# A change to a kernel

A Trainium2 kernel in raw Bass. Each change is traced through the code before it is run; then its result is given, and at the end why.

## The inputs

The reference program's inputs, by name, type and shape:

~~~text
x: float32 [16, 512, 64]
adj: float32 [16, 512, 512]
L1_gnn_W: float32 [64, 64]
L2_gnn_weight: float32 [4, 1, 64, 64]
L2_gnn_bias: float32 [1, 1, 64]
L3_gnn_weight: float32 [64, 64]
L3_gnn_bias: float32 [64]
~~~

## The kernel

This version passes the check below.

~~~python
import concourse.bass as bass
from concourse import mybir
from contextlib import ExitStack
F32 = mybir.dt.float32
F32R = mybir.dt.float32r
BF16 = mybir.dt.bfloat16
ALU = mybir.AluOpType
ACT = mybir.ActivationFunctionType
AX = mybir.AxisListType
SLOTS = 4
EPS = 1e-5
MEAN, LINEAR, CHEB0, XT, CHEB1, CHEB2, CONV = range(7)
STAGES = 7
NORMS = {MEAN: 0, LINEAR: 1, CHEB2: 2, CONV: 3}
OPERANDS = {MEAN: 0, LINEAR: 1, CHEB0: 2, CHEB1: 3, CHEB2: 4, CONV: 5}
FEEDS = {MEAN: LINEAR, LINEAR: CHEB0, CHEB0: CHEB1, CHEB1: CHEB2, CHEB2: CONV}
PARTS = {MEAN: 0, CHEB0: 1, CHEB1: 2, CHEB2: 3}
JOB_STEPS = [(s, g) for s in (LINEAR, CHEB0, CHEB1) for g in range(SLOTS)] \
    + [(CONV, 1), (CONV, 2), (CONV, 3), (MEAN, 0)]
SUM_STEPS = [(s, g) for s in (LINEAR, CHEB0, CHEB1, CHEB2) for g in range(SLOTS)]
def resnorm_kernel(nc, x, adj, w1, w2, b2, w3, b3, out):
    graphs, nodes, feat = x.shape
    P = 128
    tiles = nodes // P
    jobs = SLOTS * tiles
    groups = graphs // SLOTS
    steps = STAGES * SLOTS
    wide = 2 * feat
    assert wide == P and graphs % SLOTS == 0
    a_view = adj.rearrange("b (t p) m -> b p t m", p=P)
    x_view = x.rearrange("b (t p) f -> b p t f", p=P)
    out_view = out.rearrange("b (t p) f -> b p t f", p=P)
    ctx = ExitStack()
    with ctx:
        def sb(name, shape, dt=F32):
            return ctx.enter_context(nc.sbuf_tensor(name, shape, dt))
        def sem(name):
            return ctx.enter_context(nc.semaphore(name))
        a_rows = [sb(f"a_rows{g}", [P, tiles, nodes]) for g in range(SLOTS)]
        at_hi = sb("at_hi", [P, 2, SLOTS, tiles, nodes], F32R)
        at_lo = sb("at_lo", [P, 2, SLOTS, tiles, nodes], F32R)
        centred = [sb(f"centred{g}", [P, tiles, feat]) for g in range(SLOTS)]
        xf = [sb(f"xf{g}", [P, tiles, feat]) for g in range(SLOTS)]
        xb = [sb(f"xb{g}", [P, tiles, feat]) for g in range(SLOTS)]
        x_over_d = [sb(f"x_over_d{g}", [P, tiles, feat]) for g in range(SLOTS)]
        dx = [sb(f"dx{g}", [P, tiles, feat]) for g in range(SLOTS)]
        operand = [sb(f"operand{g}", [P, tiles, wide], F32R) for g in range(SLOTS)]
        y = [sb(f"y{g}", [P, tiles, feat]) for g in range(SLOTS)]
        part = sb("part", [P, tiles, feat])
        hi_plus_lo = sb("hi_plus_lo", [P, tiles, feat])
        square = sb("square", [P, tiles, feat + 1])
        pt_sb = [sb(f"pt_sb{r}", [P, nodes]) for r in range(2)]
        summed = sb("summed", [P, nodes], BF16)
        cols = SLOTS * tiles
        rowsum = sb("rowsum", [P, cols])
        clipped = sb("clipped", [P, cols])
        inv_deg = sb("inv_deg", [P, cols])
        inv_sum = sb("inv_sum", [P, cols])
        d = sb("d", [P, cols])
        inv_d = sb("inv_d", [P, cols])
        feat_sum = sb("feat_sum", [P, cols])
        var_eps = sb("var_eps", [P, cols])
        rstd = sb("rstd", [P, cols])
        minus_half = sb("minus_half", [P, cols])
        ident = sb("ident", [P, P])
        fold_m = {s: sb(f"fold_m{s}", [P, wide]) for s in OPERANDS if s != MEAN}
        fold_v0 = sb("fold_v0", [P, wide])
        w1_rows = sb("w1_rows", [feat, wide])
        w2_sb = sb("w2_sb", [P, 4, feat])
        b2_sb = sb("b2_sb", [P, 1, feat])
        b3_sb = sb("b3_sb", [P, 1, feat])
        w_sum = sb("w_sum", [P, 8])
        w_tmp = sb("w_tmp", [P, 2, feat])
        pt = [ctx.enter_context(nc.psum_tensor(f"pt{r}", [P, nodes], F32)) for r in range(2)]
        turned = [ctx.enter_context(nc.psum_tensor(f"turned{r}", [P, nodes], F32)) for r in range(2)]
        folded_banks = [ctx.enter_context(nc.psum_tensor(f"folded{g}", [P, nodes], F32))
                        for g in range(SLOTS)]
        folded = [bank[:, :].rearrange("p (t c) -> p t c", c=wide) for bank in folded_banks]
        first_banks = (turned[0], turned[1], folded_banks[2], folded_banks[3])
        a_loaded = [sem(f"a_loaded{g}") for g in range(SLOTS)]
        x_loaded = [sem(f"x_loaded{g}") for g in range(SLOTS)]
        xf_free = [sem(f"xf_free{g}") for g in range(SLOTS)]
        weights_loaded = sem("weights_loaded")
        turned_done = sem("turned_done")
        product_done = sem("product_done")
        fold_done = sem("fold_done")
        w1_turned = sem("w1_turned")
        at_hi_done = sem("at_hi_done")
        rows_summed = sem("rows_summed")
        pt_copied = sem("pt_copied")
        squared = sem("squared")
        hi_done = sem("hi_done")
        at_lo_done = sem("at_lo_done")
        feat_summed = sem("feat_summed")
        centred_done = sem("centred_done")
        halves_added = sem("halves_added")
        part_done = sem("part_done")
        y_done = sem("y_done")
        cheb_done = sem("cheb_done")
        variance_done = sem("variance_done")
        norm_done = sem("norm_done")
        dx_done = sem("dx_done")
        lo_done = sem("lo_done")
        clip_done = sem("clip_done")
        stats_done = sem("stats_done")
        w1_copied = sem("w1_copied")
        eyes_done = sem("eyes_done")
        setup_done = sem("setup_done")
        ident_started = sem("ident_started")
        ident_done = sem("ident_done")
        rstd_done = sem("rstd_done")
        biased_done = sem("biased_done")
        over_d_done = sem("over_d_done")
        d_done = sem("d_done")
        inv_d_done = sem("inv_d_done")
        def step_count(i, s, g):
            return i * steps + s * SLOTS + g + 1
        def norm_count(i, s, g):
            return i * (len(NORMS) * SLOTS) + NORMS[s] * SLOTS + g + 1
        def operand_count(i, s, g):
            return i * (len(OPERANDS) * SLOTS) + OPERANDS[s] * SLOTS + g + 1
        def part_count(i, s, g):
            return i * (len(PARTS) * SLOTS) + PARTS[s] * SLOTS + g + 1
        def cheb_count(i, s, g):
            return i * (2 * SLOTS) + (s == CHEB1) * SLOTS + g + 1
        def biased_count(i, s, g):
            return i * (2 * SLOTS) + (s == CHEB2) * SLOTS + g + 1
        def slot_count(i, g):
            return i * SLOTS + g + 1
        def job_count(i, job):
            return i * jobs + job + 1
        def cols_of(t, g):
            return t[:, g * tiles:(g + 1) * tiles]
        def by_row(t, g):
            return cols_of(t, g).unsqueeze(2).broadcast_to([P, tiles, feat])
        def steps_of(i, last_group):
            own = [(i, s, g) for s in range(LINEAR, STAGES) for g in range(SLOTS)]
            return own if last_group else own + [(i + 1, MEAN, g) for g in range(SLOTS)]
        def job_at(s, g, last_group, carriers=JOB_STEPS):
            if last_group or (s, g) not in carriers:
                return None
            return carriers.index((s, g))
        EYES = (CHEB0, CHEB1, CHEB2)
        SETUP_STEPS = 19
        block = ctx.enter_context(nc.Block())
        @block.sync
        def _(sp):
            def load_a(p, g):
                sp.dma_start(a_rows[g][:, :, :], a_view[p * SLOTS + g]).then_inc(a_loaded[g], 16)
            def load_x(p, g):
                sp.dma_start(centred[g][:, :, :], x_view[p * SLOTS + g]).then_inc(x_loaded[g], 16)
            def reload_a(p, slots=range(SLOTS)):
                for g in slots:
                    sp.wait_ge(turned_done, job_count(p - 1, g * tiles + tiles - 1))
                    sp.wait_ge(rows_summed, job_count(p - 1, g * tiles + tiles - 1))
                    load_a(p, g)
            def reload_x(p):
                for g in range(SLOTS):
                    sp.wait_ge(y_done, norm_count(p - 1, MEAN, g))
                    load_x(p, g)
            def store(i, slots=range(SLOTS)):
                for g in slots:
                    sp.wait_ge(norm_done, norm_count(i, CONV, g))
                    sp.dma_start(out_view[i * SLOTS + g], xf[g][:, :, :]).then_inc(xf_free[g], 16)
            sp.dma_start(w1_rows[:, 0:feat], w1).then_inc(weights_loaded, 16)
            sp.dma_start(w1_rows[:, feat:wide], w1).then_inc(weights_loaded, 16)
            for half in (0, feat):
                sp.dma_start(w2_sb[half:half + feat, :, :],
                              w2.rearrange("k o c d -> c (k o) d")).then_inc(weights_loaded, 16)
                sp.dma_start(fold_m[CONV][half:half + feat, 0:feat], w3).then_inc(weights_loaded, 16)
            sp.dma_start(b2_sb[:, 0, :], b2[0, 0, :].partition_broadcast(P)).then_inc(weights_loaded, 16)
            sp.dma_start(b3_sb[:, 0, :], b3.partition_broadcast(P)).then_inc(weights_loaded, 16)
            for g in range(SLOTS):
                load_x(0, g)
                load_a(0, g)
            reload_a(1)
            with sp.Fori(0, groups - 2) as i:
                reload_x(i + 1)
                reload_a(i + 2, range(SLOTS - 1))
                store(i, range(SLOTS - 1))
                reload_a(i + 2, (SLOTS - 1,))
                store(i, (SLOTS - 1,))
            reload_x(groups - 1)
            store(groups - 2)
            store(groups - 1)
            for g in range(SLOTS):
                sp.wait_ge(xf_free[g], 16 * groups + 16)
        @block.tensor
        def _(pe):
            def turn(p, job, banks=turned):
                g, c = job // tiles, job % tiles
                bank = banks[job % len(banks)]
                if c == 0:
                    pe.wait_ge(a_loaded[g], 16 * p + 16)
                if not isinstance(p, int) or job >= len(banks):
                    pe.wait_ge(at_lo_done, job_count(p, job) - len(banks))
                for t in range(tiles):
                    last = nc.tensor.transpose(bank[:, t * P:(t + 1) * P],
                                               a_rows[g][:, t, c * P:(c + 1) * P], ident[:, :])
                last.then_inc(turned_done, 1)
            def product(i, s, g):
                r = g % 2
                if not isinstance(i, int) or s != MEAN or g >= 2:
                    pe.wait_ge(pt_copied, step_count(i, s, g) - 2)
                if s == XT:
                    pe.wait_ge(over_d_done, slot_count(i, g))
                    for u in range(tiles // 2):
                        last = nc.tensor.transpose(pt[r][:, u * P:(u + 1) * P],
                                                   x_over_d[g][:, 2 * u:2 * u + 2, :], ident[:, :])
                    last.then_inc(product_done, 1)
                    return
                if s == MEAN:
                    pe.wait_ge(at_lo_done, job_count(i, g * tiles + tiles - 1))
                pe.wait_ge(lo_done, operand_count(i, s, g))
                for c in range(tiles):
                    for a in (at_hi, at_lo):
                        last = nc.tensor.matmul(pt[r][:, :], operand[g][:, c, :], a[:, i % 2, g, c, :],
                                                start=(c == 0 and a is at_hi),
                                                stop=(c == tiles - 1 and a is at_lo))
                last.then_inc(product_done, 1)
            def fold(i, s, g):
                r = g % 2
                pe.wait_ge(pt_copied, step_count(i, s, g))
                if (s, g) == (LINEAR, 0):
                    pe.wait_ge(setup_done, SETUP_STEPS)
                    pe.wait_ge(eyes_done, len(EYES))
                if s == XT:
                    pe.wait_ge(part_done, part_count(i, CHEB0, g))
                    for u in range(tiles // 2):
                        last = nc.tensor.matmul(folded[g][:, 2 * u:2 * u + 2, feat:wide],
                                                pt_sb[r][:, u * P:(u + 1) * P], fold_v0[:, :],
                                                start=False, stop=False, skip_group_check=True)
                    last.then_inc(fold_done, 1)
                    return
                for t in range(tiles):
                    if s == MEAN:
                        last = nc.tensor.transpose(folded[g][:, t, :], pt_sb[r][:, t * P:(t + 1) * P],
                                                   ident[:, :])
                        continue
                    last = nc.tensor.matmul(folded[g][:, t, :], pt_sb[r][:, t * P:(t + 1) * P],
                                            fold_m[s][:, :],
                                            start=(t == 0 and s not in (CHEB1, CHEB2)),
                                            stop=(t == tiles - 1), skip_group_check=True)
                last.then_inc(fold_done, 1)
            def turn_slot(g):
                for c in range(tiles):
                    turn(0, g * tiles + c, first_banks)
            pe.wait_ge(ident_done, 1)
            pe.wait_ge(weights_loaded, 16 * 8)
            nc.tensor.transpose(pt[1][:, 0:feat], w1_rows[:, :], ident[0:feat, 0:feat]).then_inc(w1_turned, 1)
            turn_slot(0)
            turn_slot(1)
            product(0, MEAN, 0)
            fold(0, MEAN, 0)
            turn_slot(2)
            pe.wait_ge(w1_copied, 1)
            product(0, MEAN, 1)
            fold(0, MEAN, 1)
            turn_slot(3)
            product(0, MEAN, 2)
            product(0, MEAN, 3)
            fold(0, MEAN, 2)
            def group(i, last_group):
                before = (i, MEAN, SLOTS - 1)
                for step in steps_of(i, last_group):
                    product(*step)
                    job = job_at(*step[1:], last_group)
                    if job is not None:
                        turn(i + 1, job)
                    fold(*before)
                    before = step
                if last_group:
                    fold(*before)
            with pe.Fori(0, groups - 1) as i:
                group(i, False)
            group(groups - 1, True)
        @block.scalar
        def _(act):
            def turned_hi(p, job, banks=turned):
                g, c = job // tiles, job % tiles
                act.wait_ge(turned_done, job_count(p, job))
                nc.scalar.activation(at_hi[:, p % 2, g, c, :], banks[job % len(banks)][:, :],
                                     ACT.Copy).then_inc(at_hi_done, 1)
            def sum_rows(p, job):
                g, t = job // tiles, job % tiles
                if t == 0:
                    act.wait_ge(a_loaded[g], 16 * p + 16)
                if g == 0 and t == 0 and not isinstance(p, int):
                    act.wait_ge(stats_done, p * SLOTS)
                    act.wait_ge(inv_d_done, p * SLOTS)
                if not (isinstance(p, int) and p == 0 and job == 0):
                    act.wait_ge(rows_summed, job_count(p, job) - 1)
                nc.scalar.activation(summed[:, :], a_rows[g][:, t, :], ACT.Copy,
                                     accum_out=rowsum[:, job:job + 1]).then_inc(rows_summed, 1)
            def copy_pt(i, s, g):
                r = g % 2
                act.wait_ge(product_done, step_count(i, s, g))
                if not isinstance(i, int) or s != MEAN or g >= 2:
                    act.wait_ge(fold_done, step_count(i, s, g) - 2)
                n = nodes if s != XT else tiles // 2 * P
                nc.scalar.activation(pt_sb[r][:, 0:n], pt[r][:, 0:n], ACT.Copy).then_inc(pt_copied, 1)
            def square_y(i, s, g):
                act.wait_ge(y_done, norm_count(i, s, g))
                nc.scalar.activation(square[:, :, 0:feat], y[g][:, :, :], ACT.Square,
                                     scale=feat ** -0.5).then_inc(squared, 1)
            def hi_first(p, g):
                act.wait_ge(centred_done, slot_count(p, g))
                if not isinstance(p, int):
                    act.wait_ge(product_done, step_count(p - 1, CONV, g))
                nc.scalar.activation(operand[g][:, :, 0:feat], centred[g][:, :, :],
                                     ACT.Copy).then_inc(hi_done, 1)
            def hi(i, s, g):
                if s == LINEAR:
                    act.wait_ge(dx_done, slot_count(i, g))
                    src = dx[g]
                elif s in (CHEB0, CHEB1):
                    act.wait_ge(cheb_done, cheb_count(i, s, g))
                    src = xf[g]
                else:
                    act.wait_ge(norm_done, norm_count(i, s, g))
                    src = xf[g]
                act.wait_ge(product_done, step_count(i, s, g))
                nc.scalar.activation(operand[g][:, :, 0:feat], src[:, :, :], ACT.Copy).then_inc(hi_done, 1)
            def hi_slot(g):
                hi_first(0, g)
                for c in range(tiles):
                    turned_hi(0, g * tiles + c, first_banks)
            def sum_slot(g, rows=range(tiles)):
                for t in rows:
                    sum_rows(0, g * tiles + t)
            hi_slot(0)
            sum_slot(0)
            hi_slot(1)
            copy_pt(0, MEAN, 0)
            sum_slot(1)
            hi_slot(2)
            square_y(0, MEAN, 0)
            copy_pt(0, MEAN, 1)
            sum_slot(2, (0, 1))
            hi_slot(3)
            hi(0, MEAN, 0)
            sum_slot(2, (2, 3))
            copy_pt(0, MEAN, 2)
            square_y(0, MEAN, 1)
            sum_slot(3, (0, 1))
            copy_pt(0, MEAN, 3)
            hi(0, MEAN, 1)
            sum_slot(3, (2, 3))
            square_y(0, MEAN, 2)
            def group(i, last_group):
                steps_now = steps_of(i, last_group)
                def incoming(n):
                    copy_pt(*steps_now[n])
                    job = job_at(*steps_now[n][1:], last_group)
                    if job is not None:
                        turned_hi(i + 1, job)
                incoming(0)
                square_y(i, MEAN, SLOTS - 1)
                hi(i, MEAN, SLOTS - 2)
                incoming(1)
                before = (i, MEAN, SLOTS - 1)
                for n, step in enumerate(steps_now if last_group else steps_now[:-1]):
                    _, s, g = step
                    if s in NORMS:
                        square_y(*step)
                    if before[1] in FEEDS:
                        hi(*before)
                    if s == CONV and not last_group:
                        hi_first(i + 1, g)
                    job = job_at(s, g, last_group, SUM_STEPS)
                    if job is not None:
                        sum_rows(i + 1, job)
                    if n + 2 < len(steps_now):
                        incoming(n + 2)
                    before = step
            with act.Fori(0, groups - 1) as i:
                group(i, False)
            group(groups - 1, True)
        @block.vector
        def _(dve):
            count = [0]
            def setup(ins):
                count[0] += 1
                ins.then_inc(setup_done, 1)
                dve.wait_ge(setup_done, count[0])
            def sum_feat(p, g):
                dve.wait_ge(x_loaded[g], 16 * p + 16)
                nc.vector.tensor_reduce(cols_of(feat_sum, g), centred[g][:, :, :], AX.X, ALU.add)\
                    .then_inc(feat_summed, 1)
            def centre(p, g):
                dve.wait_ge(feat_summed, slot_count(p, g))
                nc.vector.scalar_tensor_tensor(centred[g][:, :, :], by_row(feat_sum, g), -1.0 / feat,
                                               centred[g][:, :, :], ALU.mult, ALU.add)\
                    .then_inc(centred_done, 1)
            def lo_first(p, g):
                dve.wait_ge(hi_done, operand_count(p, MEAN, g))
                nc.vector.tensor_tensor(operand[g][:, :, feat:wide], centred[g][:, :, :],
                                        operand[g][:, :, 0:feat].bitcast(F32), ALU.subtract)\
                    .then_inc(lo_done, 1)
            def turned_lo(p, job, banks=turned):
                g, c = job // tiles, job % tiles
                dve.wait_ge(at_hi_done, job_count(p, job))
                nc.vector.tensor_tensor(at_lo[:, p % 2, g, c, :], banks[job % len(banks)][:, :],
                                        at_hi[:, p % 2, g, c, :].bitcast(F32), ALU.subtract)\
                    .then_inc(at_lo_done, 1)
            def invert(p, g):
                dve.wait_ge(rows_summed, job_count(p, g * tiles + tiles - 1))
                nc.vector.tensor_scalar(cols_of(clipped, g), cols_of(rowsum, g), 1.0, None, ALU.max)\
                    .then_inc(clip_done, 1)
                nc.vector.reciprocal(cols_of(inv_sum, g), cols_of(rowsum, g))
                dve.wait_ge(clip_done, slot_count(p, g))
                nc.vector.reciprocal(cols_of(inv_deg, g), cols_of(clipped, g)).then_inc(stats_done, 1)
            def scale_fold(i, s, g):
                if (s, g) == (CHEB2, 0):
                    dve.wait_ge(cheb_done, cheb_count(i, CHEB1, SLOTS - 1))
                elif s == CHEB1 or s == CHEB0 and g > 0:
                    dve.wait_ge(cheb_done, cheb_count(i, s, g) - 1)
                elif s in (MEAN, CHEB2) and g > 0:
                    dve.wait_ge(y_done, norm_count(i, s, g) - 1)
                dve.wait_ge(fold_done, step_count(i, s, g))
                if s == MEAN:
                    nc.vector.tensor_reduce(hi_plus_lo[:, :, :],
                                            folded[g].rearrange("p t (h f) -> p t f h", h=2), AX.X,
                                            ALU.add).then_inc(halves_added, 1)
                elif s in (CHEB0, CHEB1):
                    factor = -1.0 if s == CHEB0 else -2.0
                    nc.vector.scalar_tensor_tensor(part[:, :, :], folded[g][:, :, 0:feat], factor,
                                                   by_row(inv_sum, g), ALU.mult, ALU.mult)\
                        .then_inc(part_done, 1)
                elif s == CHEB2:
                    nc.vector.scalar_tensor_tensor(part[:, :, :], folded[g][:, :, feat:wide], -1.0,
                                                   by_row(d, g), ALU.mult, ALU.mult).then_inc(part_done, 1)
            def add_residual(i, s, g):
                if s == MEAN:
                    dve.wait_ge(halves_added, slot_count(i, g))
                    dve.wait_ge(stats_done, slot_count(i, g))
                    nc.vector.tensor_tensor(part[:, :, :], hi_plus_lo[:, :, :], by_row(inv_deg, g),
                                            ALU.mult).then_inc(part_done, 1)
                if s in PARTS:
                    dve.wait_ge(part_done, part_count(i, s, g))
                if s in (CHEB0, CHEB1):
                    if s == CHEB0:
                        dve.wait_ge(biased_done, biased_count(i, LINEAR, g))
                        dve.wait_ge(over_d_done, slot_count(i, g))
                    nc.vector.tensor_tensor(xf[g][:, :, :], part[:, :, :], dx[g][:, :, :], ALU.add)\
                        .then_inc(cheb_done, 1)
                    return
                if s == CONV:
                    dve.wait_ge(biased_done, biased_count(i, CHEB2, g))
                own = part[:, :, :] if s in PARTS else folded[g][:, :, 0:feat]
                residual = {MEAN: centred, LINEAR: xf, CHEB2: xb, CONV: xb}[s][g]
                nc.vector.tensor_tensor(y[g][:, :, :], own, residual[:, :, :], ALU.add)\
                    .then_inc(y_done, 1)
            def read_fold(i, s, g):
                scale_fold(i, s, g)
                add_residual(i, s, g)
            def sum_squares(i, s, g):
                dve.wait_ge(squared, norm_count(i, s, g))
                nc.vector.tensor_reduce(cols_of(var_eps, g), square[:, :, :], AX.X, ALU.add)\
                    .then_inc(variance_done, 1)
            def normalise(i, s, g):
                dve.wait_ge(rstd_done, norm_count(i, s, g))
                if s == MEAN:
                    dve.wait_ge(xf_free[g], 16 * i + 16)
                nc.vector.tensor_tensor(xf[g][:, :, :], y[g][:, :, :], by_row(rstd, g), ALU.mult)\
                    .then_inc(norm_done, 1)
                if s == LINEAR:
                    dve.wait_ge(norm_done, norm_count(i, s, g))
                    dve.wait_ge(d_done, slot_count(i, g))
                    nc.vector.tensor_tensor(dx[g][:, :, :], xf[g][:, :, :], by_row(d, g), ALU.mult)\
                        .then_inc(dx_done, 1)
            def lo(i, s, g):
                dve.wait_ge(hi_done, operand_count(i, FEEDS[s], g))
                src = dx[g] if s == LINEAR else xf[g]
                nc.vector.tensor_tensor(operand[g][:, :, feat:wide], src[:, :, :],
                                        operand[g][:, :, 0:feat].bitcast(F32), ALU.subtract)\
                    .then_inc(lo_done, 1)
            for g in range(SLOTS):
                nc.vector.memset(xf[g][:, 0, 0:1], 0.0).then_inc(xf_free[g], 16)
            setup(nc.vector.memset(minus_half[:, :], -0.5))
            setup(nc.vector.memset(square[:, :, feat:feat + 1], EPS))
            for s in (LINEAR, CONV):
                setup(nc.vector.memset(fold_m[s][:, feat:wide], 0.0))
            setup(nc.vector.memset(fold_v0[:, :], 0.0))
            dve.wait_ge(ident_done, 1)
            for s in EYES:
                nc.vector.tensor_tensor(fold_m[s][:, 0:feat], ident[:, 0:feat], ident[:, feat:wide],
                                        ALU.add).then_inc(eyes_done, 1)
            sum_feat(0, 0)
            centre(0, 0)
            dve.wait_ge(weights_loaded, 16 * 8)
            w1_t = fold_m[LINEAR][:, 0:feat]
            dve.wait_ge(w1_turned, 1)
            nc.vector.tensor_copy(w1_t, pt[1][:, 0:feat]).then_inc(w1_copied, 1)
            dve.wait_ge(w1_copied, 1)
            w3_c = fold_m[CONV][:, 0:feat]
            nc.vector.tensor_reduce(w_sum[:, 0:4], w2_sb[:, :, :], AX.X, ALU.add)
            nc.vector.tensor_reduce(w_sum[:, 4:5], w1_t, AX.X, ALU.add)
            nc.vector.tensor_reduce(w_sum[:, 5:6], w3_c, AX.X, ALU.add)
            nc.vector.tensor_reduce(w_sum[:, 6:7], b2_sb[:, 0, :], AX.X, ALU.add)
            setup(nc.vector.tensor_reduce(w_sum[:, 7:8], b3_sb[:, 0, :], AX.X, ALU.add))
            setup(nc.vector.scalar_tensor_tensor(w2_sb[:, :, :], w_sum[:, 0:4].unsqueeze(2).broadcast_to([P, 4, feat]),
                                                 -1.0 / feat, w2_sb[:, :, :], ALU.mult, ALU.add))
            for n, w in enumerate((w1_t, w3_c, b2_sb[:, 0, :], b3_sb[:, 0, :])):
                setup(nc.vector.scalar_tensor_tensor(w, w_sum[:, 4 + n:5 + n].broadcast_to([P, feat]),
                                                     -1.0 / feat, w, ALU.mult, ALU.add))
            w_k = [w2_sb[:, k, :] for k in range(4)]
            v1, v2, v3 = (fold_m[s][:, feat:wide] for s in (CHEB0, CHEB1, CHEB2))
            setup(nc.vector.tensor_scalar(v3, w_k[3], 2.0, None, ALU.mult))
            setup(nc.vector.scalar_tensor_tensor(v2, w_k[3], 2.0, w_k[2], ALU.mult, ALU.add))
            setup(nc.vector.tensor_scalar(v2, v2, 2.0, None, ALU.mult))
            setup(nc.vector.scalar_tensor_tensor(w_tmp[:, 0, :], w_k[3], 3.0, w_k[1], ALU.mult, ALU.add))
            setup(nc.vector.scalar_tensor_tensor(v1, w_k[2], 2.0, w_tmp[:, 0, :], ALU.mult, ALU.add))
            setup(nc.vector.tensor_tensor(w_tmp[:, 0, :], w_k[0], w_k[1], ALU.add))
            setup(nc.vector.tensor_tensor(w_tmp[:, 1, :], w_k[2], w_k[3], ALU.add))
            for h in range(2):
                rows = slice(h * feat, (h + 1) * feat)
                ins = nc.vector.scalar_tensor_tensor(fold_v0[rows, rows], w_tmp[rows, 0, :], -1.0,
                                                     w_tmp[rows, 1, :], ALU.mult, ALU.subtract)
            setup(ins)
            assert count[0] == SETUP_STEPS, count[0]
            def split_first(g, columns=range(tiles)):
                for c in columns:
                    turned_lo(0, g * tiles + c, first_banks)
            lo_first(0, 0)
            split_first(0)
            sum_feat(0, 1)
            centre(0, 1)
            invert(0, 0)
            lo_first(0, 1)
            split_first(1)
            sum_feat(0, 2)
            centre(0, 2)
            read_fold(0, MEAN, 0)
            lo_first(0, 2)
            split_first(2)
            sum_feat(0, 3)
            centre(0, 3)
            sum_squares(0, MEAN, 0)
            invert(0, 1)
            lo_first(0, 3)
            split_first(3, (0, 1))
            normalise(0, MEAN, 0)
            split_first(3, (2, 3))
            lo(0, MEAN, 0)
            read_fold(0, MEAN, 1)
            invert(0, 2)
            sum_squares(0, MEAN, 1)
            read_fold(0, MEAN, 2)
            normalise(0, MEAN, 1)
            lo(0, MEAN, 1)
            sum_squares(0, MEAN, 2)
            invert(0, 3)
            read_fold(0, MEAN, 3)
            normalise(0, MEAN, 2)
            sum_squares(0, MEAN, 3)
            lo(0, MEAN, 2)
            def group(i, last_group):
                steps_now = steps_of(i, last_group)
                def split_job(n):
                    if n < len(steps_now):
                        job = job_at(*steps_now[n][1:], last_group)
                        if job is not None:
                            turned_lo(i + 1, job)
                split_job(0)
                before = (i, MEAN, SLOTS - 1)
                for n, step in enumerate(steps_now):
                    _, s, g = step
                    if before[1] == CONV and not last_group:
                        lo_first(i + 1, before[2])
                    if s in PARTS:
                        scale_fold(*step)
                        if before[1] in NORMS:
                            normalise(*before)
                        add_residual(*step)
                    else:
                        if s != XT:
                            read_fold(*step)
                        if before[1] in NORMS:
                            normalise(*before)
                    if s in NORMS:
                        sum_squares(*step)
                    if before[1] in FEEDS:
                        lo(*before)
                    split_job(n + 1)
                    if s == XT and not last_group:
                        sum_feat(i + 1, g)
                        centre(i + 1, g)
                    if s == CONV and not last_group:
                        invert(i + 1, g)
                    before = step
                if last_group:
                    normalise(*before)
            with dve.Fori(0, groups - 1) as i:
                group(i, False)
            group(groups - 1, True)
        @block.gpsimd
        def _(pool):
            nc.gpsimd.memset(ident[:, :], 0.0).then_inc(ident_started, 1)
            pool.wait_ge(ident_started, 1)
            nc.gpsimd.affine_select(out=ident[:, :], in_=ident[:, :], compare_op=ALU.not_equal, fill=1.0,
                                    base=0, pattern=[[-1, P]], channel_multiplier=1).then_inc(ident_done, 1)
            def root(p, g):
                pool.wait_ge(rows_summed, job_count(p, g * tiles + tiles - 1))
                if not isinstance(p, int):
                    pool.wait_ge(part_done, part_count(p - 1, CHEB2, g))
                nc.gpsimd.tensor_tensor(cols_of(d, g), cols_of(rowsum, g), cols_of(minus_half, g),
                                        ALU.pow).then_inc(d_done, 1)
                pool.wait_ge(d_done, slot_count(p, g))
                nc.gpsimd.tensor_tensor(cols_of(inv_d, g), cols_of(rowsum, g), cols_of(d, g),
                                        ALU.mult).then_inc(inv_d_done, 1)
            def root_var(i, s, g):
                pool.wait_ge(variance_done, norm_count(i, s, g))
                nc.gpsimd.tensor_tensor(cols_of(rstd, g), cols_of(var_eps, g), cols_of(minus_half, g),
                                        ALU.pow).then_inc(rstd_done, 1)
            def add_bias(i, s, g):
                bias = b2_sb if s == LINEAR else b3_sb
                if (s, g) == (LINEAR, 0):
                    pool.wait_ge(setup_done, SETUP_STEPS)
                pool.wait_ge(norm_done, norm_count(i, s, g))
                nc.gpsimd.tensor_tensor(xb[g][:, :, :], xf[g][:, :, :], bias[:, :, :].broadcast_to([P, tiles, feat]),
                                        ALU.add).then_inc(biased_done, 1)
            def over_d(i, g):
                pool.wait_ge(norm_done, norm_count(i, LINEAR, g))
                pool.wait_ge(inv_d_done, slot_count(i, g))
                nc.gpsimd.tensor_tensor(x_over_d[g][:, :, :], xf[g][:, :, :], by_row(inv_d, g), ALU.mult)\
                    .then_inc(over_d_done, 1)
            pool.wait_ge(setup_done, 2)
            root(0, 0)
            root(0, 1)
            root_var(0, MEAN, 0)
            root(0, 2)
            root_var(0, MEAN, 1)
            root_var(0, MEAN, 2)
            root_var(0, MEAN, 3)
            root(0, 3)
            def group(i, last_group):
                before = (i, MEAN, SLOTS - 1)
                for step in steps_of(i, last_group):
                    _, s, g = step
                    if before[1] == LINEAR:
                        over_d(i, before[2])
                    if before[1] in (LINEAR, CHEB2):
                        add_bias(*before)
                    if s in NORMS:
                        root_var(*step)
                    if s == CONV and not last_group:
                        root(i + 1, g)
                    before = step
            with pool.Fori(0, groups - 1) as i:
                group(i, False)
            group(groups - 1, True)
_INS = ['x', 'adj', 'L1_gnn_W', 'L2_gnn_weight', 'L2_gnn_bias', 'L3_gnn_weight', 'L3_gnn_bias']
_OUTS = [((16, 512, 64), 'float32')]
def kernel(**inputs):
    import numpy as _np
    import concourse.bacc as _bacc
    from concourse import mybir as _mybir
    from concourse.bass_utils import run_bass_kernel_spmd as _run
    nc = _bacc.Bacc("TRN2", target_bir_lowering=False, num_devices=1)
    arrays, args = {}, []
    for name in _INS:
        a = _np.ascontiguousarray(inputs[name])
        arrays[f"in_{name}_dram"] = a
        args.append(nc.dram_tensor(f"in_{name}_dram", a.shape, _mybir.dt.from_np(a.dtype), kind="ExternalInput").ap())
    for i, (shape, dtype) in enumerate(_OUTS):
        dt = _mybir.dt.from_np(_np.dtype(dtype))
        args.append(nc.dram_tensor(f"out_{i}_dram", shape, dt, kind="ExternalOutput").ap())
    resnorm_kernel(nc, *args)
    r = _run(nc, [arrays], core_ids=[0])
    got = tuple(r.results[0][f"out_{i}_dram"] for i in range(len(_OUTS)))
    return got[0]
~~~

## The check

Each version is built for the chip and then run in the instruction-level simulator with its race detector on. The run must end, and the outputs must be finite and agree with the reference within bounds. A version can fail by a data race, a semaphore race, a deadlock, NaN or inf, wrong values, a read of memory that it has not written, or a refusal by the build. The simulator fills memory that was never written with NaN and refuses most reads of bytes that still belong to an earlier tile.

## Change 1, to the kernel above

~~~diff
--- before.py
+++ after.py
@@ -9,22 +9,24 @@
 AX = mybir.AxisListType
 SLOTS = 4
 EPS = 1e-5
-MEAN, LINEAR, CHEB0, XT, CHEB1, CHEB2, CONV = range(7)
-STAGES = 7
-NORMS = {MEAN: 0, LINEAR: 1, CHEB2: 2, CONV: 3}
-OPERANDS = {MEAN: 0, LINEAR: 1, CHEB0: 2, CHEB1: 3, CHEB2: 4, CONV: 5}
+MEAN, LINEAR, CHEB0, XT, CHEB1, CHEB2, CONV = STAGES = range(7)
+NORMS = (MEAN, LINEAR, CHEB2, CONV)
+PARTS = (MEAN, CHEB0, CHEB1, CHEB2)
+HANDS_ON = (MEAN, LINEAR, CHEB0, CHEB1, CHEB2, CONV)
 FEEDS = {MEAN: LINEAR, LINEAR: CHEB0, CHEB0: CHEB1, CHEB1: CHEB2, CHEB2: CONV}
-PARTS = {MEAN: 0, CHEB0: 1, CHEB1: 2, CHEB2: 3}
-JOB_STEPS = [(s, g) for s in (LINEAR, CHEB0, CHEB1) for g in range(SLOTS)] \
-    + [(CONV, 1), (CONV, 2), (CONV, 3), (MEAN, 0)]
-SUM_STEPS = [(s, g) for s in (LINEAR, CHEB0, CHEB1, CHEB2) for g in range(SLOTS)]
+PASS = [(LINEAR, g) for g in range(SLOTS)] \
+    + [(CHEB0, 0), (CHEB0, 1), (XT, 0), (CHEB0, 2), (XT, 1), (CHEB0, 3), (XT, 2), (XT, 3)] \
+    + [(CHEB1, g) for g in range(SLOTS)] + [(CHEB2, g) for g in range(SLOTS)] \
+    + [(CONV, 0), (CONV, 1), (CONV, 2), (MEAN, 0), (CONV, 3), (MEAN, 1), (MEAN, 2), (MEAN, 3)]
+LAST_PASS = [step for step in PASS if step[0] != MEAN]
+JOB_STEPS = [step for step in PASS if step[0] in (LINEAR, CHEB0, CHEB1, CONV)]
+SUM_STEPS = [step for step in PASS if step[0] in (LINEAR, CHEB0, CHEB1, CHEB2)]
 def resnorm_kernel(nc, x, adj, w1, w2, b2, w3, b3, out):
     graphs, nodes, feat = x.shape
     P = 128
     tiles = nodes // P
     jobs = SLOTS * tiles
     groups = graphs // SLOTS
-    steps = STAGES * SLOTS
     wide = 2 * feat
     assert wide == P and graphs % SLOTS == 0
     a_view = adj.rearrange("b (t p) m -> b p t m", p=P)
@@ -63,7 +65,7 @@
         rstd = sb("rstd", [P, cols])
         minus_half = sb("minus_half", [P, cols])
         ident = sb("ident", [P, P])
-        fold_m = {s: sb(f"fold_m{s}", [P, wide]) for s in OPERANDS if s != MEAN}
+        fold_m = {s: sb(f"fold_m{s}", [P, wide]) for s in HANDS_ON if s != MEAN}
         fold_v0 = sb("fold_v0", [P, wide])
         w1_rows = sb("w1_rows", [feat, wide])
         w2_sb = sb("w2_sb", [P, 4, feat])
@@ -113,14 +115,31 @@
         over_d_done = sem("over_d_done")
         d_done = sem("d_done")
         inv_d_done = sem("inv_d_done")
+        def is_first_mean(i, s):
+            return s == MEAN and isinstance(i, int) and i == 0
+        def pass_of(i, s):
+            at = i - 1 if s == MEAN else i
+            return at, LAST_PASS if isinstance(at, int) and at == groups - 1 else PASS
+        def count_in_order(i, s, g, stages, first=SLOTS):
+            if is_first_mean(i, s):
+                return first - SLOTS + g + 1
+            at, order = pass_of(i, s)
+            index = [step for step in order if step[0] in stages].index((s, g))
+            return at * sum(step[0] in stages for step in PASS) + first + index + 1
         def step_count(i, s, g):
-            return i * steps + s * SLOTS + g + 1
+            return count_in_order(i, s, g, STAGES)
+        def bank_of(i, s, g):
+            return g % 2 if is_first_mean(i, s) else pass_of(i, s)[1].index((s, g)) % 2
         def norm_count(i, s, g):
-            return i * (len(NORMS) * SLOTS) + NORMS[s] * SLOTS + g + 1
+            return count_in_order(i, s, g, NORMS)
+        def part_count(i, s, g):
+            return count_in_order(i, s, g, PARTS)
+        def handed_count(i, s, g):
+            return count_in_order(i, s, g, HANDS_ON, first=2 * SLOTS)
         def operand_count(i, s, g):
-            return i * (len(OPERANDS) * SLOTS) + OPERANDS[s] * SLOTS + g + 1
-        def part_count(i, s, g):
-            return i * (len(PARTS) * SLOTS) + PARTS[s] * SLOTS + g + 1
+            if s != MEAN:
+                return handed_count(i, {FEEDS[of]: of for of in FEEDS}[s], g)
+            return g + 1 if is_first_mean(i, s) else handed_count(i - 1, CONV, g)
         def cheb_count(i, s, g):
             return i * (2 * SLOTS) + (s == CHEB1) * SLOTS + g + 1
         def biased_count(i, s, g):
@@ -134,8 +153,7 @@
         def by_row(t, g):
             return cols_of(t, g).unsqueeze(2).broadcast_to([P, tiles, feat])
         def steps_of(i, last_group):
-            own = [(i, s, g) for s in range(LINEAR, STAGES) for g in range(SLOTS)]
-            return own if last_group else own + [(i + 1, MEAN, g) for g in range(SLOTS)]
+            return [(i + 1 if s == MEAN else i, s, g) for s, g in (LAST_PASS if last_group else PASS)]
         def job_at(s, g, last_group, carriers=JOB_STEPS):
             if last_group or (s, g) not in carriers:
                 return None
@@ -155,8 +173,8 @@
                     sp.wait_ge(rows_summed, job_count(p - 1, g * tiles + tiles - 1))
                     load_a(p, g)
             def reload_x(p):
+                sp.wait_ge(y_done, norm_count(p - 1, MEAN, SLOTS - 1))
                 for g in range(SLOTS):
-                    sp.wait_ge(y_done, norm_count(p - 1, MEAN, g))
                     load_x(p, g)
             def store(i, slots=range(SLOTS)):
                 for g in slots:
@@ -199,7 +217,7 @@
                                                a_rows[g][:, t, c * P:(c + 1) * P], ident[:, :])
                 last.then_inc(turned_done, 1)
             def product(i, s, g):
-                r = g % 2
+                r = bank_of(i, s, g)
                 if not isinstance(i, int) or s != MEAN or g >= 2:
                     pe.wait_ge(pt_copied, step_count(i, s, g) - 2)
                 if s == XT:
@@ -219,7 +237,7 @@
                                                 stop=(c == tiles - 1 and a is at_lo))
                 last.then_inc(product_done, 1)
             def fold(i, s, g):
-                r = g % 2
+                r = bank_of(i, s, g)
                 pe.wait_ge(pt_copied, step_count(i, s, g))
                 if (s, g) == (LINEAR, 0):
                     pe.wait_ge(setup_done, SETUP_STEPS)
@@ -293,7 +311,7 @@
                 nc.scalar.activation(summed[:, :], a_rows[g][:, t, :], ACT.Copy,
                                      accum_out=rowsum[:, job:job + 1]).then_inc(rows_summed, 1)
             def copy_pt(i, s, g):
-                r = g % 2
+                r = bank_of(i, s, g)
                 act.wait_ge(product_done, step_count(i, s, g))
                 if not isinstance(i, int) or s != MEAN or g >= 2:
                     act.wait_ge(fold_done, step_count(i, s, g) - 2)
@@ -355,23 +373,25 @@
                     if job is not None:
                         turned_hi(i + 1, job)
                 incoming(0)
+                hi(i, MEAN, SLOTS - 2)
                 square_y(i, MEAN, SLOTS - 1)
-                hi(i, MEAN, SLOTS - 2)
                 incoming(1)
                 before = (i, MEAN, SLOTS - 1)
                 for n, step in enumerate(steps_now if last_group else steps_now[:-1]):
                     _, s, g = step
-                    if s in NORMS:
+                    if s in NORMS and s not in PARTS:
                         square_y(*step)
                     if before[1] in FEEDS:
                         hi(*before)
+                    if s in NORMS and s in PARTS:
+                        square_y(*step)
                     if s == CONV and not last_group:
                         hi_first(i + 1, g)
+                    if n + 2 < len(steps_now):
+                        incoming(n + 2)
                     job = job_at(s, g, last_group, SUM_STEPS)
                     if job is not None:
                         sum_rows(i + 1, job)
-                    if n + 2 < len(steps_now):
-                        incoming(n + 2)
                     before = step
             with act.Fori(0, groups - 1) as i:
                 group(i, False)
@@ -403,20 +423,24 @@
                 nc.vector.tensor_tensor(at_lo[:, p % 2, g, c, :], banks[job % len(banks)][:, :],
                                         at_hi[:, p % 2, g, c, :].bitcast(F32), ALU.subtract)\
                     .then_inc(at_lo_done, 1)
-            def invert(p, g):
-                dve.wait_ge(rows_summed, job_count(p, g * tiles + tiles - 1))
-                nc.vector.tensor_scalar(cols_of(clipped, g), cols_of(rowsum, g), 1.0, None, ALU.max)\
-                    .then_inc(clip_done, 1)
-                nc.vector.reciprocal(cols_of(inv_sum, g), cols_of(rowsum, g))
-                dve.wait_ge(clip_done, slot_count(p, g))
-                nc.vector.reciprocal(cols_of(inv_deg, g), cols_of(clipped, g)).then_inc(stats_done, 1)
+            def invert(p, slots):
+                first, last = slots[0], slots[-1]
+                own = slice(first * tiles, (last + 1) * tiles)
+                dve.wait_ge(rows_summed, job_count(p, last * tiles + tiles - 1))
+                nc.vector.tensor_scalar(clipped[:, own], rowsum[:, own], 1.0, None, ALU.max)\
+                    .then_inc(clip_done, len(slots))
+                nc.vector.reciprocal(inv_sum[:, own], rowsum[:, own])
+                dve.wait_ge(clip_done, slot_count(p, last))
+                nc.vector.reciprocal(inv_deg[:, own], clipped[:, own]).then_inc(stats_done, len(slots))
             def scale_fold(i, s, g):
-                if (s, g) == (CHEB2, 0):
-                    dve.wait_ge(cheb_done, cheb_count(i, CHEB1, SLOTS - 1))
-                elif s == CHEB1 or s == CHEB0 and g > 0:
-                    dve.wait_ge(cheb_done, cheb_count(i, s, g) - 1)
-                elif s in (MEAN, CHEB2) and g > 0:
-                    dve.wait_ge(y_done, norm_count(i, s, g) - 1)
+                if s == MEAN and g > 0:
+                    dve.wait_ge(y_done, norm_count(i, MEAN, g - 1))
+                elif s in (CHEB0, CHEB1, CHEB2) and (s, g) != (CHEB0, 0):
+                    of, slot = (s, g - 1) if g > 0 else (s - 1 if s == CHEB2 else CHEB0, SLOTS - 1)
+                    if of == CHEB2:
+                        dve.wait_ge(y_done, norm_count(i, of, slot))
+                    else:
+                        dve.wait_ge(cheb_done, cheb_count(i, of, slot))
                 dve.wait_ge(fold_done, step_count(i, s, g))
                 if s == MEAN:
                     nc.vector.tensor_reduce(hi_plus_lo[:, :, :],
@@ -470,7 +494,7 @@
                     nc.vector.tensor_tensor(dx[g][:, :, :], xf[g][:, :, :], by_row(d, g), ALU.mult)\
                         .then_inc(dx_done, 1)
             def lo(i, s, g):
-                dve.wait_ge(hi_done, operand_count(i, FEEDS[s], g))
+                dve.wait_ge(hi_done, handed_count(i, s, g))
                 src = dx[g] if s == LINEAR else xf[g]
                 nc.vector.tensor_tensor(operand[g][:, :, feat:wide], src[:, :, :],
                                         operand[g][:, :, 0:feat].bitcast(F32), ALU.subtract)\
@@ -526,7 +550,7 @@
             split_first(0)
             sum_feat(0, 1)
             centre(0, 1)
-            invert(0, 0)
+            invert(0, (0,))
             lo_first(0, 1)
             split_first(1)
             sum_feat(0, 2)
@@ -537,20 +561,20 @@
             sum_feat(0, 3)
             centre(0, 3)
             sum_squares(0, MEAN, 0)
-            invert(0, 1)
+            invert(0, (1,))
             lo_first(0, 3)
             split_first(3, (0, 1))
             normalise(0, MEAN, 0)
             split_first(3, (2, 3))
             lo(0, MEAN, 0)
             read_fold(0, MEAN, 1)
-            invert(0, 2)
+            invert(0, (2,))
             sum_squares(0, MEAN, 1)
             read_fold(0, MEAN, 2)
             normalise(0, MEAN, 1)
             lo(0, MEAN, 1)
             sum_squares(0, MEAN, 2)
-            invert(0, 3)
+            invert(0, (3,))
             read_fold(0, MEAN, 3)
             normalise(0, MEAN, 2)
             sum_squares(0, MEAN, 3)
@@ -578,16 +602,21 @@
                             read_fold(*step)
                         if before[1] in NORMS:
                             normalise(*before)
-                    if s in NORMS:
+                    if s in NORMS and s not in PARTS:
                         sum_squares(*step)
                     if before[1] in FEEDS:
                         lo(*before)
-                    split_job(n + 1)
+                    if s in PARTS:
+                        split_job(n + 1)
+                    if s in NORMS and s in PARTS:
+                        sum_squares(*step)
+                    if s not in PARTS:
+                        split_job(n + 1)
                     if s == XT and not last_group:
                         sum_feat(i + 1, g)
                         centre(i + 1, g)
-                    if s == CONV and not last_group:
-                        invert(i + 1, g)
+                    if (s, g) == (CONV, 0) and not last_group:
+                        invert(i + 1, range(SLOTS))
                     before = step
                 if last_group:
                     normalise(*before)
~~~

### Trace

1. The diff in order.
- Constants: `STAGES`, `NORMS`, `PARTS` and `HANDS_ON` become ranges or tuples. `PASS` is a 28-step order with XT interleaved into CHEB0 and `(MEAN, 0)` ahead of `(CONV, 3)`. `LAST_PASS` drops MEAN.
- Carriers: `JOB_STEPS` and `SUM_STEPS` follow PASS.
- Counts: step, norm, part and operand counts come from `count_in_order`. `bank_of` picks `pt`/`pt_sb`.
- SP: `reload_x` waits once, on MEAN slot 3.
- PE and ACT: bank index. ACT reorders `hi`, `square_y`, `incoming` and `sum_rows`.
- DVE: `invert` takes several slots (`clip_done`, `stats_done` grow by 4), `scale_fold` waits change, `lo` uses `handed_count`, and `sum_squares`/`split_job` are reordered. `invert` runs once, at `(CONV, 0)`.

2. PASS indices: LINEAR 0-3; CHEB0 at 4, 5, 7, 9; XT at 6, 8, 10, 11; CHEB1 12-15; CHEB2 16-19; CONV at 20, 21, 22, 24; MEAN at 23, 25, 26, 27. JOB_STEPS has 16 entries, with job 15 on `(CONV, 3)`. SUM_STEPS has 16, ending at index 19.

3. Do the banks still alternate? The pass length 28 is even, the first MEANs use 0, 1, 0, 1, and LINEAR 0 gets 0. In LAST_PASS, `(CONV, 3)` has index 23, bank 1, after `(CONV, 2)` in bank 0. The `step_count - 2` waits therefore name the previous user of each bank.

4. Can the pipeline stall at the short distances? `(MEAN, 0)` at 23 needs `lo_first(i + 1, 0)`, issued at the top of DVE step 21, whose `hi_first` is in ACT step 20. PE reaches product 23 after fold 21, so fold 20, which DVE step 20 needs, has been issued. `(MEAN, 3)` at 27 needs `lo_first(.., 3)` at the top of DVE step 25. That needs fold 24, which PE issues after product 25. No cycle is found here.

5. Does the batched `invert` stall or break counts? At step 20 it waits for row sum 15, emitted in ACT step 19 after `incoming(21)`. Product 21 depends on `lo` of `(CHEB2, 1)`, handed on in DVE step 18. `clip_done` goes 4 to 8, and `slot_count(1, 3)` is 8. `sum_rows` waits for `stats_done` at `p * SLOTS`, reached by the single increment of 4.

6. Is `part` safe? `(CHEB1, 0)` waits for `cheb_done` of `(CHEB0, 3)`, and `(CHEB2, 0)` for `(CHEB1, 3)`. `(MEAN, 0)` follows `sum_squares` of `(CHEB2, 3)`, whose `squared` wait implies that `y` was written.

7. Is folded-bank sharing ordered? The XT fold waits for `part_done` of its own CHEB0 slot. The MEAN fold follows a product that waited on `lo_first`, issued after DVE read CONV of that slot. Accumulation in the quadrant still opens with CHEB0's `start`, and CHEB1 and CHEB2 use none. The bits are kept as the Trainium skill's PSUM page describes: in this kernel only a starting matmul clears them.

8. Store and `xf`: normalising `(MEAN, 0)` in DVE step 24 waits `xf_free[0]`. SP stores slots 0 to 2 after reloading adjacency slots 0 to 2, which needs job 11, at `(CHEB1, 3)`. That is earlier, so no stall.

9. The formula at its boundary: does a symbolic `i` equal to 0 give the prologue's counts? `is_first_mean` demands `isinstance(i, int)`. Inside `with pe.Fori(0, groups - 1) as i` it is false, since 16 graphs give 4 groups and a loop of 3 trips. A MEAN lookup on trip 0 therefore uses `at = i - 1 = -1` and the PASS order, while the prologue ran MEAN 0, 1, 2, 3 with no CONV between.
- `step_count(0, MEAN, 3)`: -28 + 4 + 27 + 1 = 4, correct.
- `norm_count(0, MEAN, 3)`: -16 + 4 + 15 + 1 = 4, correct. Slot 2 gives 3, correct.
- Slots 1 to 3 agree because they follow `(CONV, 3)` in PASS. Slot 0 precedes it, so it needs a check wherever it is looked up.

10. Who looks up MEAN slot 0 symbolically? `product(i, LINEAR, 0)` runs `pe.wait_ge(lo_done, operand_count(i, s, g))`, and `operand_count` returns `handed_count(i, MEAN, 0)`. HANDS_ON has 24 entries a pass; before `(MEAN, 0)` stand 16 + 3 = 19. On trip 0 the value is -24 + 8 + 19 + 1 = 4. The prologue's `lo_done` order is `lo_first` 0 to 3 (counts 1 to 4), then `lo(0, MEAN, 0)` as count 5. The wait should be 5 and asks for 4. On trip 1 it is 0 + 8 + 19 + 1 = 28, right for the interleaved order.

11. Does another wait order `product(0, LINEAR, 0)` after `lo(0, MEAN, 0)`? That `lo` writes `operand[0][:, :, feat:wide]`; the product reads all `wide` columns as its stationary operand. PE's earlier waits:
- `product(0, MEAN, 3)`: `at_lo_done` 16 and `lo_done` 4. The last `turned_lo` is in `split_first(3, (2, 3))`, directly before `lo(0, MEAN, 0)`, so it does not cover it.
- `fold(0, MEAN, 2)` and the LINEAR product's own bank wait: `step_count` is 5, so `pt_copied` 3. That is ACT's `copy_pt(0, MEAN, 2)`, which follows `hi(0, MEAN, 0)` but waits only for `product_done` 3 and `fold_done` 1. `hi` waits for `norm_done` 1, signalled before the `lo`.

ACT's prologue waits up to `copy_pt(0, MEAN, 2)` concern `a_loaded`, `turned_done`, `product_done`, centring, MEAN 0's `y` and `norm_done`, and row sums; all come before that `lo` on DVE or from other engines. ACT's `square_y(0, MEAN, 1)`, which would imply the later DVE work, stands after `copy_pt(0, MEAN, 2)`. No path closes it. The Trainium skill's overview says engines synchronise only through semaphores, so the write and the read are unordered.

12. Other symbolic uses of MEAN slot 0 on trip 0: `group` starts ACT with slots 2 and 3, DVE and PE with slot 3, and `reload_x` uses slot 3. Only the LINEAR 0 operand wait is hit. LINEAR 1 waits for -24 + 8 + 21 + 1 = 6, correct.

13. Forecast: the counting holds in steady state and fails only at the seam between prologue and first loop trip. PE's read of `operand[0]` for LINEAR 0 is unordered with DVE's write of its low half, whichever lands first. A race detector should report it ahead of any wrong values; no stall or build refusal was found.

Verdict before the run: it fails with a data race (chance of passing: 5 in 100).

### Result

The version failed with a data race.

~~~text
RaceCondition: Single-core race (core 0)
READ(operand0) without proper synchronization with prior op WRITE(operand0) which is DVE instruction #72, but this READ is only synchronized with DVE instructions through #71.
Prior Instruction I-2576 : DVE TensorTensor wait:S[hi_done]>=5 out=[dt.float32r@operand0_set+64:[[512, 128], [128, 4], [1, 64]]] in=[dt.float32@xf0_set:[[256, 128], [1, 256]], dt.float32@operand0_set:[[512, 128], [128, 4], [1, 64]]] op=AluOpType.subtract  update:S[lo_done]++1
Current Instruction I-407 :  PE Matmult out=[dt.float32@pt0_set:[[512, 128], [1, 512]]] in=[dt.float32r@at_hi_set:R[PE_tmp_405][[16384, 128], [1, 512]], dt.float32r@operand0_set:[[512, 128], [1, 128]]] start_tensor_calc=True stop_tensor_calc=False tile_size=(128, 128) tile_position=(0, 0) 
~~~

## Trying a fix

Steps 10 and 11 found it: the message's `operand0` read is `product(0, LINEAR, 0)`, and its DVE #72 is `lo(0, MEAN, 0)`, raising `lo_done` to 5. The PE wait needs 24i + 5, CONV 3's steady-state count; changing `handed_count` would also alter DVE's `hi_done` waits.

~~~diff
--- before.py
+++ after.py
@@ -138,4 +138,6 @@
             return count_in_order(i, s, g, HANDS_ON, first=2 * SLOTS)
         def operand_count(i, s, g):
+            if (s, g) == (LINEAR, 0):
+                return handed_count(i - 1, CONV, SLOTS - 1)
             if s != MEAN:
                 return handed_count(i, {FEEDS[of]: of for of in FEEDS}[s], g)
~~~

The wait becomes 5 on trip 0, covering the late `lo`, and 29 on trip 1, one above the old 28. In later trips PE has already waited for that count before `product(i, MEAN, 3)`, so the higher wait adds no stall. The last group asks 77, which `lo_first(3, 3)` supplies. Other counts stay unchanged. The remaining risk is a fault in later trips that the early stop hid; recounting the hand-over orders found none. Chance of passing: 88 in 100.

The patched version passed the check.

The run confirms that trip 0 is now ordered and that no second fault lay behind the first in the simulator; the patched version was not run on a chip. The fault is cured and nothing of the change is given up. In later trips the extra count is one that PE has already waited for. `handed_count(i, MEAN, 0)` still gives 4 for a symbolic 0, but no other printed line looks it up on trip 0.

## Why change 1 failed

The rule, from the Trainium skill's overview, is that engines run in parallel and synchronise only through semaphores. The old kernel's count, `i * 24 + 4 + 0 + 1`, held PE until the low half was written, because there all four `lo_first` came before the `lo` of MEAN slot 0 in the loop, as in the prologue. On a chip the matmul may read the old low half, depending on timing; not run.

The trace in hindsight. Step 10 decided it, with step 11 ruling out another ordering path; the message confirms both. Step 5 is false for the first trip: it says of the wait at `p * SLOTS` that it is "reached by the single increment of 4". For `p` = 1 the value 4 comes from the prologue's four `invert(0, (g,))` calls, one increment each; the batched increment serves `p` = 2 onwards. The conclusion there still holds. The pass of the patched version bears out, on the simulator, steps 4, 5 and 8 on stalls and step 12's claim that only this wait is hit.

To carry over. When semaphore counts are derived from a reordered loop schedule, evaluate each count on the first loop trip against the order the prologue really increments in. A special case keyed on a Python integer does not apply to a symbolic loop index that equals 0.
